# Four graph layers: attention, normalized aggregation with MLP, adjacency products, attention

A Trainium2 kernel in raw Bass, and a series of changes to it. Each change is traced through the code, then its result is given.

The kernel runs each graph layer over the batches with the steps of `for_batches`, which adds one step before and one after so that the engines work on neighbouring batches at once. In `l1a` PE multiplies the scaled features in `FR` by `AT` into `psS`, DVE scales the sums into `agS`, ACT and DVE split them into high and low parts in `agHL`, and PE multiplies those by `w1HL` into the four `zbanks`. ACT drains each bank into a row of `Z1`, from which DVE takes batch-norm statistics. Counting semaphores order the engines: `ag_ps` and `ag_ok` for the sums, `aghi_ok` and `aglo_ok` for the parts, `z_ps` for a filled bank and `z_ok` for a drained one. ACT gives `z_ok` a first 4 so that PE can fill the banks for batch 0.

## The inputs

The reference program's inputs, by name, type and shape:

~~~text
x: float32 [8, 1024, 128]
adj: float32 [1024, 1024]
L0_gnn_W: float32 [128, 128]
L0_gnn_b_lin: float32 [128]
L0_gnn_b: float32 [128]
L1_gnn_W1: float32 [256, 128]
L1_gnn_b1: float32 [256]
L1_gnn_g1: float32 [256]
L1_gnn_be1: float32 [256]
L1_gnn_W2: float32 [128, 256]
L1_gnn_b2: float32 [128]
L1_gnn_g2: float32 [128]
L1_gnn_be2: float32 [128]
L2_gnn_W: float32 [3, 128, 128]
L2_gnn_bias: float32 [128]
L3_gnn_W: float32 [128, 128]
L3_gnn_a: float32 [256, 1]
~~~

## The kernel

This version passes the check below. Parts that the changes do not touch are left out, as marked.

~~~python
from contextlib import ExitStack
import concourse.bass as bass
from concourse import mybir
P = 128
EPS = 1e-5
NEG = 1e16
BIG = 1e30
NCONST = 8
CLAMP = 1e20
F32, F32R, BF16 = mybir.dt.float32, mybir.dt.float32r, mybir.dt.bfloat16
ALU, ACT = mybir.AluOpType, mybir.ActivationFunctionType
EQ = ALU.is_equal
class Batch:
    def __init__(self, b, n, p, count):
        self.b, self.n, self.p = b, n, p
        known = isinstance(b, int)
        self.prev = not known or b >= 1
        self.cur = not known or 0 <= b < count
        self.nxt = not known or b < count - 1
        self.index = b if known else None
def before(eng, count, body):
    body(Batch(-1, -1, 1, count))
def batches(eng, count, body):
    body(Batch(0, 0, 0, count))
    with eng.Fori(0, (count - 2) // 2) as i:
        body(Batch(i * 2 + 1, i, 1, count))
        body(Batch(i * 2 + 2, i + 1, 0, count))
    body(Batch(count - 1, (count - 1) // 2, 1, count))
def after(eng, count, body):
    body(Batch(count, count // 2, 0, count))
def for_batches(eng, count, body):
    before(eng, count, body)
    batches(eng, count, body)
    after(eng, count, body)
def graph_layers(nc, a, out):
    B, N, C = a["x"].shape
    NT = N // P
    HT = NT // 2
    HN = N // 2
    HB = a["w1t"].shape[1] // P
    assert C == P and NT == 8 and HB == 2 and B % 2 == 0
    with ExitStack() as ctx:
        def sb(name, shape, dt=F32):
            return ctx.enter_context(nc.sbuf_tensor(name, shape, dt))
        def sem(name):
            return ctx.enter_context(nc.semaphore(name))
        X = sb("X", [P, B, NT, C])
        AT = sb("AT", [P, NT, N], F32R)
        agHL = sb("agHL", [P, 2, N], F32R)
        G = sb("G", [P, NT, N], BF16)
        FR = sb("FR", [P, 2, 2, N], F32R)
# ... lines 52 to 78 left out
        def region(kb, size_kb):
            return arena[:, kb * 256:(kb + size_kb) * 256]
        bnst2 = bnst[:].rearrange("p h a b -> p (h a b)")
        xin = a["x"].rearrange("b (t p) c -> p (b t) c", p=P)
# ... lines 83 to 88 left out
        T = region(20, 16).rearrange("p (q n) -> p q n", q=4)
        U = region(36, 8).rearrange("p (q n) -> p q n", q=2)
        PT = region(44, 32).rearrange("p (q m n) -> p q m n", q=2, m=NT)
        OT = region(76, 4).rearrange("p (q n) -> p q n", q=2)
        Y = region(80, 4).rearrange("p (q t c) -> p q t c", q=2, c=C)
        Z1 = region(0, 64).rearrange("p (h n) -> p h n", h=HB)
        Z1f = region(0, 64)
        DU, DD = (agHL[:, i].rearrange("p (t n) -> p t n", t=NT) for i in range(2))
        agS = region(72, 8).rearrange("p (q n) -> p q n", q=2)
        UDL = region(32, 24).rearrange("p (q k n) -> p q k n", q=2, k=3)
        zn = region(56, 4)
# ... lines 100 to 104 left out
        def ps(name, shape):
            return ctx.enter_context(nc.psum_tensor(name, shape, F32))
        psS = [ps("psS0", [P, N]), ps("psS1", [P, N])]
        psT = [ps("psT0", [P, HN]), ps("psT1", [P, HN])]
        psO, psB = ps("psO", [P, HN]), ps("psB", [P, HN])
        consts_in, ident_ok, setup_ok, g_cast, at_cast, tri_ok, h32_ok, wa_ps, wa_ok, g3_ok = (
            sem(n) for n in ("consts_in", "ident_ok", "setup_ok", "g_cast", "at_cast", "tri_ok", "h32_ok",
# ... lines 112 to 116 left out
        diag_ok, dg_ok, dg_l, dg_ln, dg_step, dinv_ok, db_ps, dinvb_ok = (
            sem(n) for n in ("diag_ok", "dg_ok", "dg_l", "dg_ln", "dg_step", "dinv_ok", "db_ps", "dinvb_ok"))
        (ahi_ok, alo_ok, ag_ps, ag_ok, z_ps, z_ok, zst_ok, bn1_mv, bn1_l, bn1_ln, bn1_step, bn1_nw, bn1_ok,
         relu_ok, z2_ps, z2_ok, z2st_ok, bn2_mv, bn2_l, bn2_ln, bn2_step, bn2_nw, bn2_ok) = (
            sem(n) for n in ("ahi_ok alo_ok ag_ps ag_ok z_ps z_ok zst_ok bn1_mv bn1_l bn1_ln bn1_step bn1_nw "
                             "bn1_ok relu_ok z2_ps z2_ok z2st_ok bn2_mv bn2_l bn2_ln bn2_step bn2_nw bn2_ok").split())
        (zn_ok, c_ps, c_y, c_bn, c_mv, c_l, c_ln, c_step, c_nw, c_x, e_hi, e_lo, e_xb, e_ps, e_ok, e_out, e_y,
         e_bn, e_mv, e_l, e_ln, e_step, e_nw, e_x) = (
            sem(n) for n in ("zn_ok c_ps c_y c_bn c_mv c_l c_ln c_step c_nw c_x e_hi e_lo e_xb e_ps e_ok e_out e_y "
                             "e_bn e_mv e_l e_ln e_step e_nw e_x").split())
        def att_semaphores(tag):
            names = ("scores_done mask_done zero_done w_done exp_done tr_done pt_done pv_done ot_done back_done "
                     "bn_done lnexp_done newt_done norm_done xt_ps xt_ok ht_ps hi_ok lo_ok hn_ps hn_ok xb_ok u_ok "
                     "s_ps s_ok sb_ps nm_ok rs_ok mv_ok l_ok newt_step y0_ok").split()
            sems = {n: sem(f"{tag}_{n}") for n in names}
            sems["x_in"] = [sem(f"{tag}_x_in{i}") for i in range(2)]
            sems["out_ok"] = [sem(f"{tag}_out_ok{i}") for i in range(2)]
            return sems
        A0, A3 = att_semaphores("l0"), att_semaphores("l3")
        block = ctx.enter_context(nc.Block())
        def v4(t):
            return t.rearrange("p (t c) -> p t c", c=C)
        def xrow(b, t):
            return X2[:, bass.ds(b * N + t * C, C)]
        def zrow(h, b, c0, n):
            return Z1f[:, bass.ds(b * N + (h * B * N + c0), n)]
        def xall(b):
            return X2[:, bass.ds(b * N, N)]
        def alone(eng):
            eng.sem_inc(gate, 1)
        BACK_AT = {0: (1, 5), 3: (1, 4)}
        Y_AT = {0: (2, 6), 3: (3,6)}
        LN_EXP_AT = {0: (3, 6), 3: (2,5)}
        REFINE_AT = {0: (5, 7), 3: (5,7)}
        NORM_AT = {0: (5, 7), 3: (4,6)}
        def att_pe(pe, L, A):
            def scores(q, r, s):
                hi, lo = FR[:, q, 0], FR[:, q, 1]
                cs = slice(r * P, (r + 1) * P)
                for ch in range(2):
                    o = psS[r % 2][:, ch * HN:(ch + 1) * HN]
                    cc = slice(ch * HN, (ch + 1) * HN)
                    nc.tensor.matmul(o, hi[:, cs], hi[:, cc], start=True, stop=False)
                    nc.tensor.matmul(o, hi[:, cs], lo[:, cc], start=False, stop=False)
                    mm = nc.tensor.matmul(o, lo[:, cs], hi[:, cc], start=False, stop=True)
                mm.then_inc(A["scores_done"], 1)
            def body(k, steps=range(NT)):
                b, p = k.b, k.p
                for r in steps:
                    s = b * NT + r
                    if L == 0 and k.index == B and r == 1:
                        pe.wait_ge(dinv_ok, 1)
                        for t in range(NT):
                            tr = nc.tensor.transpose(psS[0][:, t * P:(t + 1) * P],
                                                     dinv[:, t:t + 1].broadcast_to([P, P]), ident[:])
                        tr.then_inc(db_ps, 1)
                    if L == 0 and (k.cur if r < NT - 1 else k.nxt):
                        if r == NT - 1:
                            pe.wait_ge(A["lo_ok"], b * 2 + 4)
                        if k.prev or (k.cur and r >= 1):
                            pe.wait_ge(A["mask_done"], s)
                        if r < NT - 1:
                            scores(p, r + 1, s + 1)
                        else:
                            scores(1 - p, 0, s + 1)
                    if k.prev and r == 0 or k.cur and r >= 1:
# ... lines 183 to 192 left out
                    if (k.prev and r <= 4) or (k.cur and r >= 5):
                        j = (r - 1) % 4
                        if j == 0:
# ... lines 196 to 199 left out
                            if r == 5:
                                pe.wait_ge(A["hn_ok"], b * 2 + 2)
                        q = p if r >= 5 else 1 - p
                        hq = (((r - 1) // 4) - 1) % 2
                        ms = (2 * j, 2 * j + 1)
# ... lines 205 to 219 left out
                    if r in BACK_AT[L] and k.prev:
# ... lines 221 to 227 left out
                        elif k.nxt:
                            pe.wait_ge(A["lo_ok"] if L == 0 else A["s_ok"], b * 2 + 4 if L == 0 else b + 2)
                        else:
                            pe.wait_ge(A["y0_ok"], half_no)
                        for t in range(HT):
# ... lines 233 to 237 left out
                    if r in (0, 2):
                        if r == 0:
                            pe.wait_ge(A["x_in"][1 - p], (k.n + (1 if p else 0)) * 16 + 16)
                            if k.cur:
                                pe.wait_ge(A["hn_ok"], b * 2 + 2)
# ... lines 243 to 250 left out
                    if L == 0 and r in (3, 4):
                        if k.index == -1:
                            pe.wait_ge(w0_in, 32)
                        if r == 3:
                            pe.wait_ge(A["xt_ok"], b * 2 + 4)
                        else:
                            pe.wait_ge(A["lo_ok"], b * 2 + 3)
                        nc.tensor.matmul(psB[:], w0[:], xT[:, (r - 3) * HN:(r - 2) * HN],
                                         start=True, stop=True).then_inc(A["ht_ps"], 1)
                    if L == 3 and r == 3:
# ... lines 261 to 265 left out
                    if r in (6, 7):
# ... lines 267 to 270 left out
                        elif k.prev:
                            pe.wait_ge(A["y0_ok"], b * 2)
                        else:
                            pe.wait_ge(A["lo_ok"] if L == 0 else A["s_ok"], b * 2 + 4 if L == 0 else b + 2)
                        for t in range(HT):
                            tt = (r - 6) * HT + t
                            o, xt = psB[:, t * P:(t + 1) * P], xT[:, tt * P:(tt + 1) * P]
                            if L == 0:
                                mm = nc.tensor.transpose(o, xt, ident[:])
                            else:
                                mm = nc.tensor.matmul(o, xt, w3[:], start=True, stop=True)
                        mm.then_inc(A["hn_ps"], 1)
            return body
        def att_act(act, L, A):
            def aux(b, p, r, cur):
                if r in (0, 2):
                    act.wait_ge(A["xt_ps"], b * 2 + 3 + r // 2)
                    if r == 0 and cur:
                        act.wait_ge(A["hn_ps"], b * 2 + 2)
                    nc.scalar.copy(xT[:, r // 2 * HN:(r // 2 + 1) * HN], psB[:]).then_inc(A["xt_ok"], 1)
                if L == 0 and r in (3, 4):
                    act.wait_ge(A["ht_ps"], b * 2 + r)
                    nc.scalar.activation(FR[:, 1 - p, 0, (r - 3) * HN:(r - 2) * HN], psB[:], ACT.Identity,
                                         bias=blin).then_inc(A["hi_ok"], 1)
                if L == 3 and r == 3:
                    act.wait_ge(A["s_ps"], b + 2)
                    nc.scalar.copy(scol[:, 1 - p, :, :].rearrange("p t k -> p (t k)"),
                                   psB[:, 0:NT * 4]).then_inc(A["s_ok"], 1)
                if r in (6, 7):
                    act.wait_ge(A["hn_ps"], b * 2 + r - 3)
                    nc.scalar.copy(hN[:, 1 - p, (r - 6) * HT:(r - 5) * HT, :], v4(psB[:])).then_inc(A["hn_ok"], 1)
            def ln_exp(b, r):
                h = LN_EXP_AT[L].index(r)
                half_no = b * 2 - 2 + h
                act.wait_ge(A["mv_ok"], half_no + 1)
                nc.scalar.activation(newt[:, h, 0, 0:HT], mv[:, h, 0:HT, 1], ACT.Ln,
                                     bias=epsc[:]).then_inc(A["l_ok"], 1)
                act.wait_ge(A["l_ok"], half_no + 1)
                nc.scalar.activation(newt[:, h, 1, 0:HT], newt[:, h, 0, 0:HT], ACT.Exp,
                                     scale=-0.5).then_inc(A["lnexp_done"], 1)
            def exponentials(b, p, r):
                if L == 3 and r % 2 == 0:
                    act.wait_ge(A["nm_ok"], b * HT + r // 2 + 1)
                act.wait_ge(A["w_done"], b * NT + r + 1)
                i = p * NT + r
                nc.scalar.activation(T[:, r % 4, :], T[:, r % 4, :], ACT.Exp, bias=negmax[:, i:i + 1],
                                     scale=-1.0, accum_out=sums[:, i:i + 1]).then_inc(A["exp_done"], 1)
            def body(k, steps=range(NT)):
                b, p = k.b, k.p
                for r in steps:
# ... lines 321 to 330 left out
                    if k.prev and r == 0 or k.cur and r >= 1:
# ... lines 332 to 335 left out
                        for half in range(2):
                            act.wait_ge(A["tr_done"], s * 2 - 1 + half)
                            nc.scalar.copy(PT[:, hq, half * HT:(half + 1) * HT, j * P:(j + 1) * P],
                                           v4(psT[half][:])).then_inc(A["pt_done"], 1)
                    if k.cur:
# ... lines 341 to 343 left out
                    if k.prev and r in (0, 4 if L == 0 else 3):
                        h = 1 if r else 0
                        half_no = b * 2 - 2 + h
                        act.wait_ge(A["pv_done"], half_no + 1)
                        nc.scalar.copy(OT[:, h, :], psO[:]).then_inc(A["ot_done"], 1)
                    if k.prev and r in NORM_AT[L]:
                        h = NORM_AT[L].index(r)
# ... lines 351 to 380 left out
        def att_dve(dve, L, A):
            def body(k):
                b, p = k.b, k.p
                for r in range(NT):
# ... lines 385 to 465 left out
                    if k.prev and r in REFINE_AT[L]:
# ... lines 467 to 469 left out
                        refine(dve, mv[:, h, 0:HT, 1], mv[:, h, 0:HT, 0], newt[:, h, :, 0:HT], rstd[:, h, 0:HT],
                               nbias[:, h, 0:HT], A["newt_step"], half_no, A["newt_done"])
            return body
        def degrees(dve):
            for t in range(NT):
                nc.vector.tensor_tensor_reduce(diag_tmp[:, t, :], G[:, t, t * P:(t + 1) * P], ident[:], 1.0, 0.0,
                                               ALU.mult, ALU.add, deg[:, 2, t:t + 1]).then_inc(diag_ok, 1)
            dve.wait_ge(diag_ok, NT)
            nc.vector.scalar_tensor_tensor(deg[:, 3, :], deg[:, 2, :], 1.0, deg[:, 1, :], ALU.add,
                                           ALU.add).then_inc(dg_ok, 1)
            dve.wait_ge(dg_ok, 1)
            nc.vector.tensor_tensor(deg[:, 3, :], deg[:, 3, :], deg[:, 0, :], ALU.subtract).then_inc(dg_ok, 1)
        def scaled_hi(act, b, p):
            act.wait_ge(A0["norm_done"], b * 2 + 2)
            alone(act)
            for t in range(NT):
                h = nc.scalar.activation(FR[:, p, 0, t * P:(t + 1) * P], xrow(b, t), ACT.Copy, scale=dinv[:, t:t + 1])
            h.then_inc(ahi_ok, 1)
        def scaled_lo(dve, b, p):
            dve.wait_ge(ahi_ok, b + 1)
            alone(dve)
            for t in range(NT):
                lo = nc.vector.scalar_tensor_tensor(FR[:, p, 1, t * P:(t + 1) * P], xrow(b, t), dinv[:, t:t + 1],
                                                    FR[:, p, 0, t * P:(t + 1) * P].bitcast(F32), ALU.mult,
                                                    ALU.subtract)
            lo.then_inc(alo_ok, 1)
        def refine(dve, var, mean, tmp, y_out, nb_out, step, turn, done, eps=EPS):
            y0, q, f = tmp[:, 1], tmp[:, 2], tmp[:, 3]
            nc.vector.tensor_tensor(q, y0, y0, ALU.mult).then_inc(step, 1)
            dve.wait_ge(step, turn * 4 + 1)
            nc.vector.scalar_tensor_tensor(f, var, eps, q, ALU.add, ALU.mult).then_inc(step, 1)
            dve.wait_ge(step, turn * 4 + 2)
            nc.vector.tensor_scalar(q, f, -0.5, 1.5, ALU.mult, ALU.add).then_inc(step, 1)
            dve.wait_ge(step, turn * 4 + 3)
            nc.vector.tensor_tensor(y_out, y0, q, ALU.mult).then_inc(step, 1)
            dve.wait_ge(step, turn * 4 + 4)
            nc.vector.scalar_tensor_tensor(nb_out, mean, -1.0, y_out, ALU.mult, ALU.mult).then_inc(done, 1)
        def out_banks(k):
            return psT if k.index == B else (psO, psB)
        @block.sync
        def _(sp):
# ... lines 511 to 528 left out
            def l0(k):
                if k.nxt and k.index not in (-1, 0):
                    sp.wait_ge(A0["xt_ps"], k.b * 2)
                    sp.wait_ge(A0["xb_ok"], k.b)
                    sp.dma_start(xs[:, 1 - k.p], xin[:, bass.ds((k.b + 1) * NT, NT), :]).then_inc(
                        A0["x_in"][1 - k.p], 16)
            for_batches(sp, B, l0)
            def l3(k):
                if k.nxt:
                    sp.wait_ge(e_x, k.b + 2)
                    alone(sp)
                    if k.prev:
                        sp.wait_ge(A3["xt_ps"], k.b * 2)
                    alone(sp)
                    sp.dma_start(xs[:, 1 - k.p].rearrange("p t c -> p (t c)"), xall(k.b + 1)).then_inc(
                        A3["x_in"][1 - k.p], 16)
# ... lines 545 to 548 left out
        def _(pool):
# ... lines 550 to 555 left out
            def h_sum(k):
                for q in range(2):
                    pool.wait_ge(A0["lo_ok"], k.b * 2 + 3 + q)
                    cs = slice(q * HN, (q + 1) * HN)
                    nc.gpsimd.tensor_tensor(xT[:, cs], FR[:, 1 - k.p, 0, cs].bitcast(F32),
                                            FR[:, 1 - k.p, 1, cs].bitcast(F32), ALU.add).then_inc(h32_ok, 1)
            before(pool, B, h_sum)
            pool.wait_ge(consts_in, 16 * NCONST)
# ... lines 564 to 566 left out
            def l0(k):
                if k.nxt:
                    h_sum(k)
                if k.index == 0:
# ... lines 571 to 574 left out
                    pool.wait_ge(tri_ok, NT)
                for bb, par in ([(0, 0)] if k.index == 0 else []) + ([(k.b + 1, 1 - k.p)] if k.nxt else []):
                    pool.wait_ge(A0["xt_ps"], bb * 2 + 2)
                    nc.gpsimd.tensor_tensor(v4(xall(bb)), xs[:, par], bias0[:].unsqueeze(1).broadcast_to([P, NT, C]),
                                            ALU.add).then_inc(A0["xb_ok"], 1)
            batches(pool, B, l0)
            pool.wait_ge(ag_ps, 2 * B)
            pool.wait_ge(z_ps, 4 * B)
            for t in range(NT):
                blk = AT[:, t, t * P:(t + 1) * P]
# ... lines 585 to 592 left out
            def l2(k):
                if k.nxt:
                    pool.wait_ge(c_x, k.b + 2)
                    if k.prev:
                        pool.wait_ge(e_bn, k.b * NT)
                        pool.wait_ge(e_x, k.b)
                    nc.gpsimd.tensor_tensor(xb2[:, 1 - k.p], v4(xall(k.b + 1)),
                                            bias2[:].unsqueeze(1).broadcast_to([P, NT, C]), ALU.add).then_inc(e_xb, 1)
            for_batches(pool, B, l2)
            def l3(k):
                if not k.cur:
                    return
                for r in range(NT):
                    s = k.b * NT + r
                    pool.wait_ge(A3["mask_done"], s + 1)
                    if k.prev or r >= 2:
                        pool.wait_ge(A3["w_done"], s - 1)
                    alone(pool)
                    nc.gpsimd.tensor_scalar(U[:, r % 2, :], T[:, r % 4, :], 0.2, scol[:, k.p, r, 1:2],
                                            ALU.mult, ALU.add).then_inc(A3["u_ok"], 1)
            for_batches(pool, B, l3)
        @block.tensor
        def _(pe):
            pe.wait_ge(ident_ok, 1)
            for_batches(pe, B, att_pe(pe, 0, A0))
            pe.wait_ge(consts_in, 16 * NCONST)
            zbanks = (psT[0], psT[1], psO, psB)
            def l1a(k):
                b, p = k.b, k.p
                if k.cur:
                    pe.wait_ge(alo_ok, b + 1)
                    if k.index == 0:
                        pe.wait_ge(tri_ok, NT)
                        pe.wait_ge(w1_ok, 2)
                    if k.prev:
                        pe.wait_ge(ag_ok, b * 2)
                    for q in range(2):
                        for m in range(NT):
                            for part in range(2):
                                mm = nc.tensor.matmul(psS[p][:, q * HN:(q + 1) * HN], FR[:, p, part, m * P:(m + 1) * P],
                                                      AT[:, m, q * HN:(q + 1) * HN], start=(m == 0 and part == 0),
                                                      stop=(m == NT - 1 and part == 1))
                        mm.then_inc(ag_ps, 1)
                if k.prev:
                    pe.wait_ge(z_ok, b * 4)
                    for i in range(4):
                        h, q = i % 2, i // 2
                        pe.wait_ge(aglo_ok, b * 2 - 1 + q)
                        for wp, part in ((0, 0), (0, 1), (1, 0)):
                            mm = nc.tensor.matmul(zbanks[i][:], w1HL[:, wp, h * P:(h + 1) * P],
                                                  agHL[:, part, q * HN:(q + 1) * HN], start=(wp == part),
                                                  stop=(wp == 1))
                        mm.then_inc(z_ps, 1)
            for_batches(pe, B, l1a)
            pe.wait_ge(z_ok, 4 * B + 3)
            nc.tensor.matmul(psO[:, 0:2], w3t[:], acol[:], start=True, stop=True).then_inc(wa_ps, 1)
            def l1b(k):
                if not k.cur:
                    return
                b, p = k.b, k.p
                if k.prev:
                    pe.wait_ge(z2_ok, b * 2)
                for q in range(2):
                    pe.wait_ge(relu_ok, b * 4 + q * 2 + 2)
                    for h in range(HB):
                        mm = nc.tensor.matmul(psS[p][:, q * HN:(q + 1) * HN], w2t[:, h, :],
                                              zrow(h, b, q * HN, HN), start=(h == 0), stop=(h == HB - 1))
                    mm.then_inc(z2_ps, 1)
            for_batches(pe, B, l1b)
            def adj_part(p, banks, diag, ranges, upper):
                for q in range(2):
                    first = True
                    for m in (range(NT - 1, -1, -1) if upper else range(NT)):
                        c0, c1 = ranges(m, q)
                        for part in range(2):
                            x_m = FR[:, p, part, m * P:(m + 1) * P]
                            if c1 > c0:
                                mm = nc.tensor.matmul(banks(c0, c1), x_m, AT[:, m, c0:c1], start=first, stop=True,
                                                      skip_group_check=True)
                                first = False
                        for part in range(2):
                            x_m = FR[:, p, part, m * P:(m + 1) * P]
                            if diag is not None and m // HT == q:
                                mm = nc.tensor.matmul(banks(m * P, (m + 1) * P), x_m, diag[:, m, :], start=first,
# ... lines 677 to 679 left out
            def psd(c0, c1):
                return psT[c0 // HN][:, c0 % HN:c0 % HN + c1 - c0]
            def l2(k):
                b, p = k.b, k.p
                def z2_rows():
                    if k.nxt:
                        pe.wait_ge(zn_ok, b + 2)
                        if k.prev:
                            pe.wait_ge(e_y, b * 2)
                        for t in range(NT):
                            tr = nc.tensor.transpose((psO if t < HT else psB)[:, t % HT * P:(t % HT + 1) * P],
                                                     zn[:, t * P:(t + 1) * P], ident[:])
                        tr.then_inc(c_ps, 1)
                def upper():
                    if k.cur:
                        pe.wait_ge(e_lo, b + 1)
                        if k.index == 0:
                            pe.wait_ge(lower_ok, 2 * NT)
                        if k.prev:
                            pe.wait_ge(e_ok, b * 3 - 2)
                        adj_part(p, lambda c0, c1: psS[0][:, c0:c1], DU,
                                 lambda m, q: (q * HN, min(m * P, (q + 1) * HN)), True)
                if k.index == 0:
                    upper()
                    z2_rows()
                else:
                    z2_rows()
                    upper()
# ... lines 708 to 720 left out
                if k.cur:
                    if k.prev:
                        pe.wait_ge(e_ok, b * 3)
                    adj_part(p, lambda c0, c1: psS[1][:, c0:c1], None,
                             lambda m, q: (max(m * P, q * HN), (q + 1) * HN), False)
                    adj_part(p, psd, DD, lambda m, q: (0, 0), False)
            l3, first = att_pe(pe, 3, A3), Batch(-1, -1, 1, B)
            before(pe, B, l2)
            batches(pe, B, l2)
            pe.wait_ge(e_y, 2 * B)
            pe.wait_ge(e_ok, 3 * B - 2)
            l3(first, range(3))
            after(pe, B, l2)
            l3(first, range(3, NT))
            pe.wait_ge(e_y, 2 * B + 2)
            batches(pe, B, l3)
            after(pe, B, l3)
        @block.scalar
        def _(act):
            act.preload_act_table_set("natural_log_exp_and_others")
            for_batches(act, B, att_act(act, 0, A0))
            def ln_exp(src, tmp, bias, l, l_value, done):
                nc.scalar.activation(tmp[:, 0], src, ACT.Ln, bias=bias).then_inc(l, 1)
                act.wait_ge(l, l_value)
                nc.scalar.activation(tmp[:, 1], tmp[:, 0], ACT.Exp, scale=-0.5).then_inc(done, 1)
            zbanks = (psT[0], psT[1], psO, psB)
            act.sem_inc(z_ok, 4)
            def l1a(k):
                b, p = k.b, k.p
                if k.prev:
                    for q in range(2):
                        act.wait_ge(ag_ok, b * 2 + 1 + q)
                        alone(act)
                        nc.scalar.copy(agHL[:, 0, q * HN:(q + 1) * HN],
                                       agS[:, 1 - p, q * HN:(q + 1) * HN]).then_inc(aghi_ok, 1)
                if k.nxt and k.index not in (-1, 0):
                    act.wait_ge(ag_ps, b * 2)
                    scaled_hi(act, b + 1, 1 - p)
                if k.prev:
                    for i in range(4):
                        h, q = i % 2, i // 2
                        act.wait_ge(z_ps, b * 4 - 3 + i)
                        alone(act)
                        nc.scalar.activation(zrow(h, b - 1, q * HN, HN), zbanks[i][:], ACT.Identity,
                                             bias=b1c[:, h:h + 1]).then_inc(z_ok, 1)
            for_batches(act, B, l1a)
            act.wait_ge(bn1_mv, 1)
            ln_exp(bnmv[:, :, 1], newt[:, 0, :, 0:HB], epsc[:], bn1_l, 1, bn1_ln)
            act.wait_ge(bn1_ok, 2)
            def l1b(k):
                b, p = k.b, k.p
                if k.nxt:
                    for i in range(2 * HB):
                        z = zrow(i % HB, b + 1, i // HB * HN, HN)
                        nc.scalar.activation(z, z, ACT.Relu, bias=bnsc[:, 1, i % HB:i % HB + 1],
                                             scale=bnsc[:, 0, i % HB:i % HB + 1]).then_inc(relu_ok, 1)
            for_batches(act, B, l1b)
            act.wait_ge(bn2_mv, 1)
            ln_exp(bnmv[:, 0:1, 1], newt[:, 0, :, 0:1], epsc[:], bn2_l, 1, bn2_ln)
            def norm(b, src, i, done):
                for t in range(NT):
                    n = nc.scalar.activation(xrow(b, t), src[:, t, :], ACT.Identity, bias=nbias[:, i, t:t + 1],
                                             scale=rstd[:, i, t:t + 1])
                n.then_inc(done, 1)
            def l2(k):
                b, p = k.b, k.p
                if k.nxt:
                    act.wait_ge(c_mv, b + 2)
                    ln_exp(mv[:, 0, :, 1], newt[:, 0], epsc[:], c_l, b + 2, c_ln)
                    act.wait_ge(c_x, b + 2)
                    if k.cur:
                        act.wait_ge(e_ps, b * 3) if k.prev else None
                    alone(act)
                    nc.scalar.copy(FR[:, 1 - p, 0, :], xall(b + 1)).then_inc(e_hi, 1)
                if k.cur:
                    act.wait_ge(e_ps, b * 3 + 1)
                    nc.scalar.copy(UDL[:, p, 0, :], psS[0][:]).then_inc(e_ok, 1)
                if k.prev:
                    act.wait_ge(e_mv, b)
                    ln_exp(mv[:, 1, :, 1], newt[:, 1], epsc[:], e_l, b, e_ln)
                if k.cur:
                    act.wait_ge(e_ps, b * 3 + 2)
                    nc.scalar.copy(UDL[:, p, 1, :], psS[1][:]).then_inc(e_ok, 1)
                    act.wait_ge(e_ps, b * 3 + 3)
                    for q in range(2):
                        n = nc.scalar.copy(UDL[:, p, 2, q * HN:(q + 1) * HN], psT[q][:])
                    n.then_inc(e_ok, 1)
                if k.prev and k.index not in (B - 1, B):
# ... lines 809 to 811 left out
            l3, first = att_act(act, 3, A3), Batch(-1, -1, 1, B)
            before(act, B, l2)
            batches(act, B, l2)
            l3(first, range(4))
            act.wait_ge(e_nw, B - 1)
            norm(B - 2, xb2[:, (B - 2) % 2], 1, e_x)
            after(act, B, l2)
            l3(first, range(4, NT))
            batches(act, B, l3)
            after(act, B, l3)
        @block.vector
        def _(dve):
            for_batches(dve, B, att_dve(dve, 0, A0))
            dve.sem_inc(ag_ok, 2)
            dve.sem_inc(z2_ok, 2)
            dve.sem_inc(e_y, 2)
            def l1a(k):
                b, p = k.b, k.p
                if k.prev:
                    for q in range(2):
                        cs = slice(q * HN, (q + 1) * HN)
                        dve.wait_ge(ag_ps, b * 2 - 1 + q)
                        nc.vector.tensor_tensor(agS[:, 1 - p, cs], psS[1 - p][:, cs], dinvb[:, cs],
                                                ALU.mult).then_inc(ag_ok, 1)
                    for q in range(2):
                        cs = slice(q * HN, (q + 1) * HN)
                        dve.wait_ge(aghi_ok, b * 2 - 1 + q)
                        nc.vector.tensor_tensor(agHL[:, 1, cs], agS[:, 1 - p, cs], agHL[:, 0, cs].bitcast(F32),
                                                ALU.subtract).then_inc(aglo_ok, 1)
                if k.nxt and k.index not in (-1, 0):
                    scaled_lo(dve, b + 1, 1 - p)
                for bb in {B - 1: (), B: (B - 2, B - 1)}.get(k.index, (b - 1,) if k.prev else ()):
                    for i in range(4):
                        h, q = i % 2, i // 2
                        dve.wait_ge(z_ok, bb * 4 + 5 + i)
                        nc.vector.bn_stats(bnst2[:, bass.ds(bb * 12 + h * 12 * B + q * 6, 6)],
                                           zrow(h, bb, q * HN, HN)).then_inc(zst_ok, 1)
            for_batches(dve, B, l1a)
            def bn_affine(n, gamma, beta, mv_done, ln_done, step, nw, ok, i):
                for h in range(n):
                    m = nc.vector.bn_aggr(bnmv[:, h, :], bnst[:, h].rearrange("p a b -> p (a b)"))
                m.then_inc(mv_done, 1)
                dve.wait_ge(mv_done, 1)
                dve.wait_ge(ln_done, 1)
                refine(dve, bnmv[:, 0:n, 1], bnmv[:, 0:n, 0], newt[:, 0, :, 0:n], bnsc[:, 4, 0:n], bnsc[:, 5, 0:n],
                       step, 0, nw, EPS)
                dve.wait_ge(nw, 1)
                nc.vector.tensor_tensor(bnsc[:, i, 0:n], bnsc[:, 4, 0:n], gamma, ALU.mult).then_inc(ok, 1)
                nc.vector.tensor_tensor(bnsc[:, i + 1, 0:n], bnsc[:, 5, 0:n], gamma, ALU.mult).then_inc(nw, 1)
                dve.wait_ge(nw, 2)
                nc.vector.tensor_tensor(bnsc[:, i + 1, 0:n], bnsc[:, i + 1, 0:n], beta, ALU.add).then_inc(ok, 1)
            dve.wait_ge(zst_ok, 4 * B)
            bn_affine(HB, g1c, be1c, bn1_mv, bn1_ln, bn1_step, bn1_nw, bn1_ok, 0)
            def l1b(k):
                if not k.cur:
                    return
                g_row = G2[:, bass.ds(k.b * N, N)]
                nc.vector.tensor_scalar(g_row, g_row, 0.0, BIG, EQ, ALU.mult).then_inc(g3_ok, 1)
                for q in range(2):
                    dve.wait_ge(z2_ps, k.b * 2 + 1 + q)
                    alone(dve)
                    nc.vector.tensor_scalar(zrow(0, k.b, q * HN, HN), psS[k.p][:, q * HN:(q + 1) * HN], b2c, None,
                                            ALU.add).then_inc(z2_ok, 1)
                for q in range(2):
                    dve.wait_ge(z2_ok, k.b * 2 + 3 + q)
                    nc.vector.bn_stats(bnst2[:, bass.ds(k.b * 12 + q * 6, 6)],
                                       zrow(0, k.b, q * HN, HN)).then_inc(z2st_ok, 1)
            dve.wait_ge(wa_ps, 1)
            for col, src, scale in ((0, 0, -1.0), (1, 0, -0.2), (2, 1, -1.0), (3, 1, -0.2)):
# ... lines 881 to 886 left out
            def l2(k):
                b, p = k.b, k.p
                def layer_stats(src, i, turn, y_sem, y_value, bn, mv_done):
                    for t in range(NT):
                        dve.wait_ge(y_sem, y_value + t // HT)
                        nc.vector.bn_stats(stats[:, i, t, :], src[:, t, :]).then_inc(bn, 1)
                    dve.wait_ge(bn, turn * NT + NT)
                    alone(dve)
                    for t in range(NT):
                        m = nc.vector.bn_aggr(mv[:, i, t, :], stats[:, i, t, :])
                    m.then_inc(mv_done, 1)
                if k.nxt:
                    if k.cur:
                        dve.wait_ge(c_ps, b + 1)
                    nc.vector.tensor_scalar(zn[:], zrow(0, b + 1, 0, N), bnsc[:, 2, 0:1], bnsc[:, 3, 0:1], ALU.mult,
                                            ALU.add).then_inc(zn_ok, 1)
                    dve.wait_ge(c_ps, b + 2)
                    if k.cur:
                        dve.wait_ge(c_x, b + 1)
                    for h in range(2):
                        nc.vector.tensor_tensor(Yc[:, h * HT:(h + 1) * HT, :].rearrange("p t c -> p (t c)"),
                                                (psO, psB)[h][:], X2[:, bass.ds((b + 1) * N + h * HN, HN)],
                                                ALU.add).then_inc(c_y, 1)
                    layer_stats(Yc, 0, b + 1, c_y, b * 2 + 3, c_bn, c_mv)
# ... lines 911 to 927 left out
                if k.nxt:
                    dve.wait_ge(c_x, b + 2)
                    dve.wait_ge(e_hi, b + 2)
                    nc.vector.tensor_tensor(FR[:, 1 - p, 1, :], xall(b + 1), FR[:, 1 - p, 0, :].bitcast(F32),
                                            ALU.subtract).then_inc(e_lo, 1)
                if k.prev:
# ... lines 934 to 948 left out
def kernel(x, adj, L0_gnn_W, L0_gnn_b_lin, L0_gnn_b, L1_gnn_W1, L1_gnn_b1, L1_gnn_g1, L1_gnn_be1, L1_gnn_W2,
# ... lines 950 to 953 left out
    def lay(v):
        return np.ascontiguousarray(np.asarray(v))
    cols = np.concatenate([np.asarray(v).reshape(-1, P) for v in (
        L0_gnn_b_lin, L1_gnn_b1, L1_gnn_g1, L1_gnn_be1, L1_gnn_b2, L1_gnn_g2, L1_gnn_be2)])
# ... lines 958 to 965 left out
    aps = {n: nc.dram_tensor(f"{n}_dram", v.shape, mybir.dt.from_np(v.dtype), kind="ExternalInput").ap()
           for n, v in arrays.items()}
    out = nc.dram_tensor("out_dram", x.shape, F32, kind="ExternalOutput").ap()
    graph_layers(nc, aps, out)
    r = run_bass_kernel_spmd(nc, [{f"{n}_dram": v for n, v in arrays.items()}], core_ids=[0])
    return r.results[0]["out_dram"]
~~~

## The check

Each version is built for the chip and then run in the instruction-level simulator with its race detector on. The run must end, and the outputs must be finite and agree with the reference within bounds. A version can fail by a data race (a PSUM bank conflict among them), a semaphore race, a deadlock, NaN or inf, wrong values, a read of memory that it has not written, or a refusal by the build. The simulator fills memory that was never written with NaN and refuses most reads of bytes that still belong to an earlier tile.

## Change 1, to the kernel above

~~~diff
--- before.py
+++ after.py
@@ -142,6 +142,8 @@
             return Z1f[:, bass.ds(b * N + (h * B * N + c0), n)]
         def xall(b):
             return X2[:, bass.ds(b * N, N)]
+        def parts(k):
+            return FR[:, B % 2] if k.index == B else agHL
         def alone(eng):
             eng.sem_inc(gate, 1)
         BACK_AT = {0: (1, 5), 3: (1, 4)}
@@ -634,13 +636,13 @@
                                                       stop=(m == NT - 1 and part == 1))
                         mm.then_inc(ag_ps, 1)
                 if k.prev:
-                    pe.wait_ge(z_ok, b * 4)
                     for i in range(4):
                         h, q = i % 2, i // 2
+                        pe.wait_ge(z_ok, b * 4 + 1 + i)
                         pe.wait_ge(aglo_ok, b * 2 - 1 + q)
                         for wp, part in ((0, 0), (0, 1), (1, 0)):
                             mm = nc.tensor.matmul(zbanks[i][:], w1HL[:, wp, h * P:(h + 1) * P],
-                                                  agHL[:, part, q * HN:(q + 1) * HN], start=(wp == part),
+                                                  parts(k)[:, part, q * HN:(q + 1) * HN], start=(wp == part),
                                                   stop=(wp == 1))
                         mm.then_inc(z_ps, 1)
             for_batches(pe, B, l1a)
@@ -751,17 +753,17 @@
                     for q in range(2):
                         act.wait_ge(ag_ok, b * 2 + 1 + q)
                         alone(act)
-                        nc.scalar.copy(agHL[:, 0, q * HN:(q + 1) * HN],
+                        nc.scalar.copy(parts(k)[:, 0, q * HN:(q + 1) * HN],
                                        agS[:, 1 - p, q * HN:(q + 1) * HN]).then_inc(aghi_ok, 1)
                 if k.nxt and k.index not in (-1, 0):
                     act.wait_ge(ag_ps, b * 2)
                     scaled_hi(act, b + 1, 1 - p)
-                if k.prev:
+                for bb in {B - 1: (), B: (B - 2, B - 1)}.get(k.index, (b - 1,) if k.prev else ()):
                     for i in range(4):
                         h, q = i % 2, i // 2
-                        act.wait_ge(z_ps, b * 4 - 3 + i)
+                        act.wait_ge(z_ps, bb * 4 + 1 + i)
                         alone(act)
-                        nc.scalar.activation(zrow(h, b - 1, q * HN, HN), zbanks[i][:], ACT.Identity,
+                        nc.scalar.activation(zrow(h, bb, q * HN, HN), zbanks[i][:], ACT.Identity,
                                              bias=b1c[:, h:h + 1]).then_inc(z_ok, 1)
             for_batches(act, B, l1a)
             act.wait_ge(bn1_mv, 1)
@@ -836,7 +838,7 @@
                     for q in range(2):
                         cs = slice(q * HN, (q + 1) * HN)
                         dve.wait_ge(aghi_ok, b * 2 - 1 + q)
-                        nc.vector.tensor_tensor(agHL[:, 1, cs], agS[:, 1 - p, cs], agHL[:, 0, cs].bitcast(F32),
+                        nc.vector.tensor_tensor(parts(k)[:, 1, cs], agS[:, 1 - p, cs], parts(k)[:, 0, cs].bitcast(F32),
                                                 ALU.subtract).then_inc(aglo_ok, 1)
                 if k.nxt and k.index not in (-1, 0):
                     scaled_lo(dve, b + 1, 1 - p)
~~~

The change has PE wait on `z_ok` once per bank at `b * 4 + 1 + i`, moves the last batch's split parts from `agHL` to `FR[:, B % 2]`, and has ACT drain the last two batches together. Two things are to be checked: whether each `z_ok` value PE awaits can be reached before the `z_ps` increment that follows it, and whether `FR[:, B % 2]` is free when ACT writes it.

`act.sem_inc(z_ok, 4)` gives `z_ok` its first 4, and each of ACT's drains adds 1 after `act.wait_ge(z_ps, bb * 4 + 1 + i)`. At index 0 `k.prev` is false, so neither engine touches a bank there. At b = 1 PE reaches `pe.wait_ge(z_ok, b * 4 + 1 + i)` with i = 0 and asks for 5. The fifth count is ACT's drain of batch 0, bank 0. That drain waits for `z_ps` >= 1. The first `z_ps` increment is `mm.then_inc(z_ps, 1)` at the end of the group that PE is holding back. So `z_ok` stays at 4 and `z_ps` at 0, and each engine waits for the other.

B is even, so `FR[:, B % 2]` is `FR[:, 0]`, last read by PE for batch B - 2. ACT's copy at index B waits for `ag_ok` >= 2B + 1 + q, which DVE posts after `ag_ps` >= 2B - 1 + q, a count from the later matmuls of batch B - 1. The buffer would be free by then, but the circle at b = 1 closes long before index B.

Verdict: it deadlocks.

Result: the version deadlocked.

~~~text
DeadlockException: Deadlock detected!
simulate(): machine quiescent with 5 timeline(s) still parked — deadlock:
  Core 0: PE waits for ACT, ACT waits for PE.
  The program has branches, so an instruction said to be still to come may never run.
  Core 0: PE is stuck at I-1621 (RegisterAlu, just before kernel.py:644): z_ok (Sem138) is 4 and must be >= 5. ACT I-3946 (Activation, kernel.py:766) would add 1, but comes 2 instructions after I-3939, where ACT is stuck; 15 more instructions would add to it.
  Core 0: ACT is stuck at I-3939 (EventSemaphore, just before kernel.py:766): z_ps (Sem137) is 0 and must be >= 1. PE I-1625 (Matmult, kernel.py:644) would add 1, but comes 3 instructions after I-1621, where PE is stuck; 15 more instructions would add to it.
[cut]
~~~

## Change 2, to the kernel above

~~~diff
--- before.py
+++ after.py
@@ -142,6 +142,8 @@
             return Z1f[:, bass.ds(b * N + (h * B * N + c0), n)]
         def xall(b):
             return X2[:, bass.ds(b * N, N)]
+        def parts(k):
+            return FR[:, B % 2] if k.index == B else agHL
         def alone(eng):
             eng.sem_inc(gate, 1)
         BACK_AT = {0: (1, 5), 3: (1, 4)}
@@ -634,13 +636,13 @@
                                                       stop=(m == NT - 1 and part == 1))
                         mm.then_inc(ag_ps, 1)
                 if k.prev:
-                    pe.wait_ge(z_ok, b * 4)
                     for i in range(4):
                         h, q = i % 2, i // 2
+                        pe.wait_ge(z_ok, b * 4 - 3 + i)
                         pe.wait_ge(aglo_ok, b * 2 - 1 + q)
                         for wp, part in ((0, 0), (0, 1), (1, 0)):
                             mm = nc.tensor.matmul(zbanks[i][:], w1HL[:, wp, h * P:(h + 1) * P],
-                                                  agHL[:, part, q * HN:(q + 1) * HN], start=(wp == part),
+                                                  parts(k)[:, part, q * HN:(q + 1) * HN], start=(wp == part),
                                                   stop=(wp == 1))
                         mm.then_inc(z_ps, 1)
             for_batches(pe, B, l1a)
@@ -751,7 +753,7 @@
                     for q in range(2):
                         act.wait_ge(ag_ok, b * 2 + 1 + q)
                         alone(act)
-                        nc.scalar.copy(agHL[:, 0, q * HN:(q + 1) * HN],
+                        nc.scalar.copy(parts(k)[:, 0, q * HN:(q + 1) * HN],
                                        agS[:, 1 - p, q * HN:(q + 1) * HN]).then_inc(aghi_ok, 1)
                 if k.nxt and k.index not in (-1, 0):
                     act.wait_ge(ag_ps, b * 2)
@@ -836,7 +838,7 @@
                     for q in range(2):
                         cs = slice(q * HN, (q + 1) * HN)
                         dve.wait_ge(aghi_ok, b * 2 - 1 + q)
-                        nc.vector.tensor_tensor(agHL[:, 1, cs], agS[:, 1 - p, cs], agHL[:, 0, cs].bitcast(F32),
+                        nc.vector.tensor_tensor(parts(k)[:, 1, cs], agS[:, 1 - p, cs], parts(k)[:, 0, cs].bitcast(F32),
                                                 ALU.subtract).then_inc(aglo_ok, 1)
                 if k.nxt and k.index not in (-1, 0):
                     scaled_lo(dve, b + 1, 1 - p)
~~~

The change replaces PE's single `z_ok` wait per batch by one per bank at `b * 4 - 3 + i`, and keeps the last batch's split parts in `FR[:, B % 2]` instead of `agHL`. Two things are to be checked: whether each `z_ok` value covers the previous drain of `zbanks[i]`, and whether all earlier reads of `FR[:, B % 2]` end before `parts(k)` is written there.

ACT starts `z_ok` at 4 and adds 1 per drain, so the drain of batch j, bank i brings it to 4 + 4j + i + 1. At index b PE fills `zbanks[i]` with batch b - 1 over batch b - 2, whose drain gives 4 + 4(b - 2) + i + 1 = 4b - 3 + i, the value awaited. At b = 1 the values 1 to 4 are all met by the one `sem_inc`, the same event that met `b * 4`. PE may now fill one bank while ACT drains another, but each holds HN = 512 fp32 values, 2 KiB, a whole bank, so the two never meet in one.

B is even, so the last parts go to `FR[:, 0]`, which PE read for batch B - 2; batch B - 1 lies in `FR[:, 1]`. ACT's copy waits for `ag_ok` >= 2B + 1 + q, posted by DVE after `ag_ps` >= 2B - 1 + q, from batch B - 1. The Trainium skill's TensorE page says matmuls complete in program order, so batch B - 2's reads are over. DVE's low part follows through `aghi_ok`, and PE reads the same `parts(k)`.

Verdict: it passes the check.

Result: the version passed the check.

## Change 3, on top of change 2

~~~diff
--- before.py
+++ after.py
@@ -636,9 +636,9 @@
                                                       stop=(m == NT - 1 and part == 1))
                         mm.then_inc(ag_ps, 1)
                 if k.prev:
+                    pe.wait_ge(z_ok, b * 4)
                     for i in range(4):
                         h, q = i % 2, i // 2
-                        pe.wait_ge(z_ok, b * 4 - 3 + i)
                         pe.wait_ge(aglo_ok, b * 2 - 1 + q)
                         for wp, part in ((0, 0), (0, 1), (1, 0)):
                             mm = nc.tensor.matmul(zbanks[i][:], w1HL[:, wp, h * P:(h + 1) * P],
@@ -758,12 +758,12 @@
                 if k.nxt and k.index not in (-1, 0):
                     act.wait_ge(ag_ps, b * 2)
                     scaled_hi(act, b + 1, 1 - p)
-                if k.prev:
+                for bb in {B - 1: (), B: (B - 2, B - 1)}.get(k.index, (b - 1,) if k.prev else ()):
                     for i in range(4):
                         h, q = i % 2, i // 2
-                        act.wait_ge(z_ps, b * 4 - 3 + i)
+                        act.wait_ge(z_ps, bb * 4 + 1 + i)
                         alone(act)
-                        nc.scalar.activation(zrow(h, b - 1, q * HN, HN), zbanks[i][:], ACT.Identity,
+                        nc.scalar.activation(zrow(h, bb, q * HN, HN), zbanks[i][:], ACT.Identity,
                                              bias=b1c[:, h:h + 1]).then_inc(z_ok, 1)
             for_batches(act, B, l1a)
             act.wait_ge(bn1_mv, 1)
~~~

The change restores PE's single `z_ok` wait at `b * 4` and has ACT skip its drain at index `B - 1`, draining the last two batches at index `B`. Two things are to be checked: whether PE's `z_ok` wait and ACT's `z_ps` waits can all be met in that order, and whether ACT's last `parts(k)` copies leave intact the `agHL` data PE may still read.

At index B - 1 PE waits for `z_ok` >= 4B - 4, which is the first 4 plus the drains of batches 0 to B - 3, all made by ACT up to index B - 2. PE then posts `z_ps` up to 4B - 4 for batch B - 2. At index B ACT, after its copies, drains batch B - 2, waiting for `z_ps` >= 4B - 7 + i, all posted by PE at index B - 1. That lifts `z_ok` to 4B, which is what PE awaits at index B. PE then posts up to 4B, and ACT's drains of batch B - 1 wait for exactly those counts. Each wait rests on an earlier step, so both engines advance.

ACT's copies at index B stand before its `z_ps` waits for batch B - 2, so PE may still be reading `agHL`. With `k.index == B` they go to `FR[:, 0]`, and DVE's low part goes there too. The copies wait for `ag_ok` >= 2B + 1 + q, which follows `ag_ps` counts of batch B - 1. PE completes matmuls in program order, so its reads of `FR[:, 0]` for batch B - 2 have ended. `agHL` stays intact.

Verdict: it passes the check.

Result: the version passed the check.

## Change 4, to the kernel above

~~~diff
--- before.py
+++ after.py
@@ -634,9 +634,9 @@
                                                       stop=(m == NT - 1 and part == 1))
                         mm.then_inc(ag_ps, 1)
                 if k.prev:
-                    pe.wait_ge(z_ok, b * 4)
                     for i in range(4):
                         h, q = i % 2, i // 2
+                        pe.wait_ge(z_ok, b * 4 - 3 + i)
                         pe.wait_ge(aglo_ok, b * 2 - 1 + q)
                         for wp, part in ((0, 0), (0, 1), (1, 0)):
                             mm = nc.tensor.matmul(zbanks[i][:], w1HL[:, wp, h * P:(h + 1) * P],
~~~

The change replaces PE's `z_ok` wait at `b * 4` before the four `zbanks` groups by a wait at `b * 4 - 3 + i` before each group. Two things are to be checked: whether each value implies that ACT has drained the previous contents of `zbanks[i]`, counting its initial `sem_inc`, and whether `agHL` stays unwritten until the matmuls that read it have finished.

ACT's `act.sem_inc(z_ok, 4)` comes before its `l1a`, and every drain adds 1 in the order batch, then bank. The drain of batch j, bank i therefore brings `z_ok` to 4 + 4j + i + 1. At index b PE overwrites batch b - 2 in `zbanks[i]`, whose drain is count 4(b - 2) + i + 5 = 4b - 3 + i, the value in the new wait. ACT's queue is strict FIFO, so the count covers that drain and those before it. At b = 1 the values 1 to 4 lie within the first 4. At b = 2 bank 0 needs 5, the drain of batch 0, bank 0, whose own wait is for `z_ps` >= 1, posted by PE at b = 1.

ACT writes `agHL[:, 0]` at index b only after its own drains at index b - 1, which waited for `z_ps` up to 4(b - 1). That count is attached to the last matmul of batch b - 2, so PE's reads of the old parts have finished. DVE's low part waits for `aghi_ok` >= 2b - 1 + q, the count of that copy, so it comes later still.

Verdict: it passes the check.

Result: the version passed the check.

## Change 5, on top of change 3

~~~diff
--- before.py
+++ after.py
@@ -636,9 +636,9 @@
                                                       stop=(m == NT - 1 and part == 1))
                         mm.then_inc(ag_ps, 1)
                 if k.prev:
-                    pe.wait_ge(z_ok, b * 4)
                     for i in range(4):
                         h, q = i % 2, i // 2
+                        pe.wait_ge(z_ok, b * 4 - 3 + i)
                         pe.wait_ge(aglo_ok, b * 2 - 1 + q)
                         for wp, part in ((0, 0), (0, 1), (1, 0)):
                             mm = nc.tensor.matmul(zbanks[i][:], w1HL[:, wp, h * P:(h + 1) * P],
~~~

The change replaces PE's `z_ok` wait at `b * 4` by one wait per bank at `b * 4 - 3 + i`, with ACT's drains of the last two batches still grouped at index `B`. Two things are to be checked: whether each value implies that `zbanks[i]` has been drained of the previous batch, and whether PE and ACT can both advance through `z_ok` and `z_ps` at index `B`.

The drain of batch j, bank i raises `z_ok` to 4 + 4j + i + 1, counting the first 4 from `act.sem_inc(z_ok, 4)`. PE at index b replaces batch b - 2 in `zbanks[i]`, and 4 + 4(b - 2) + i + 1 equals the awaited 4b - 3 + i. At index B that is 4B - 3 + i, the drain of batch B - 2 from the same bank. The other banks may still be draining, but the four tensors of 512 fp32 values each fill a 2 KiB bank. The Trainium skill's PSUM page counts a collision only within one bank, so PE and ACT do not collide.

At index B - 1 PE needs 4B - 7 + i, drains of batch B - 3 that ACT makes at index B - 2, and it posts `z_ps` up to 4B - 4. At index B ACT's drains of batch B - 2 wait for `z_ps` >= 4B - 7 + i, posted by PE at index B - 1, and raise `z_ok` to 4B - 3 + i one by one. PE fills each bank and posts 4B - 3 + i, which ACT's drains of batch B - 1 await. No wait depends on a step behind it, so both engines finish.

Verdict: it passes the check.

Result: the version passed the check.
